# A change to a kernel

A Trainium2 kernel in raw Bass. Each change is traced through the code before it is run; then its result is given, and at the end why.

## The inputs

From the reference program:

~~~python
kernel_name = 'mk_perceiver_d1_seqx_r4_761e1c'
~~~

The reference program's inputs, by name, type and shape:

~~~text
x: float32 [2, 256, 256]
ctx_1024: float32 [2, 4096, 256]
L0_xattn_w_q: float32 [256, 256]
L0_xattn_w_kv: float32 [256, 32]
L0_xattn_w_concat: float32 [256, 256]
L0_attn_W_qkv: float32 [256, 3072]
L0_attn_b_qkv: float32 [3072]
L0_attn_W_out: float32 [1024, 256]
L0_attn_b_out: float32 [256]
L0_ffn_gate_w: float32 [16, 256]
L0_ffn_gate_bias: float32 [16]
L0_ffn_Wg: float32 [16, 128, 256]
L0_ffn_Wu: float32 [16, 128, 256]
L0_ffn_Wd: float32 [16, 256, 128]
L0_ffn_Ws_g: float32 [256, 256]
L0_ffn_Ws_u: float32 [256, 256]
L0_ffn_Ws_d: float32 [256, 256]
~~~

## The kernel

This version passes the check below. Parts that the changes do not touch are left out, as marked.

~~~python
from contextlib import ExitStack
import numpy as np
import concourse.bass as bass
from concourse import mybir
ALU = mybir.AluOpType
ACT = mybir.ActivationFunctionType
AX = mybir.AxisListType.X
F32 = mybir.dt.float32
BF16 = mybir.dt.bfloat16
I32 = mybir.dt.int32
F32R = mybir.dt.float32r
P = 128
B, L, D = 2, 256, 256
S = 4096
T = B * L // P
KD = D // P
XH, XD = 16, 16
KT = S // P
CW = 512
NCH = XH * L // CW
NBLK = CW // P
QUADS = KT // 4
VW = 32
AH, AD = 16, 64
DIM = AH * AD
NPAIR = AH // 2
AQ = KD * 2 * P
VG = 512
NCYC = NPAIR * B
E, I = 16, 128
NE = 2 + E
EU = KD * 2 * P
NG, TG, TOPK = 4, 2, 4
RU, RD, RG, RH = 4, 3, 3, 3
# ... lines 35 to 37 left out
FOR_EXP, FOR_MAX = slice(0, 64), slice(64, 128)
LEAD = NBLK + 1
SUMS_AT = 12
NPAIR_K = S // 1024
PRO = [("xT", 0), ("kv", 0, 0), ("qT", 0, 0), ("ks", 0, 0), ("ks", 0, 1), ("qs", 0), ("max", 0, 0, 0), ("max", 0, 1, 0),
# ... lines 43 to 47 left out
       ("qs", 5), ("rows", 0)]
LATER = [("kv", 1, 0), ("qs", 6), ("v", 1, 0), ("ks", 1, 0), ("ks", 1, 1), ("ks", 1, 2), ("ks", 1, 3), ("kv", 1, 1),
         ("qs", 7), ("ks", 1, 4), ("ks", 1, 5), ("ks", 1, 6), ("ks", 1, 7), ("v", 1, 1)]
NCHUNK = B * NCH
def placed():
# ... lines 53 to 55 left out
    for c in range(8, NCHUNK):
        at.setdefault((c - 2, 14), []).append(("qs", c))
    for g in range(1, NCHUNK):
        at.setdefault((g - 1, 30), []).append(("rows", g))
# ... lines 60 to 63 left out
AHEAD_OF = [(c, blk, kp) for c in range(1, NCHUNK) for blk in range(NBLK) for kp in range(NPAIR_K)][NPAIR_K:]
def pair_at(g, s):
    n = (g * KT + s) // 2
    return AHEAD_OF[n] if n < len(AHEAD_OF) else None
def turns():
    exp_turn, max_turn = {}, {}
    for what in PRO:
        ring = max_turn if what[0] == "max" else exp_turn
# ... lines 72 to 82 stand in the diff
EXP_TURN, MAX_TURN = turns()
CYCLES = [(p, b) for p in range(NPAIR - 2) for b in range(B)] + [(p, b) for b in range(B) for p in (NPAIR - 2, NPAIR - 1)]
CYCLE_OF = {pb: n for n, pb in enumerate(CYCLES)}
LAST_OF = [max(n for n, (p, b) in enumerate(CYCLES) if b == batch) for batch in range(B)]
def fills():
    at = {1: [("q", 1), ("v", 0, 2), ("k", 1), ("v", 0, 3)]}
# ... lines 89 to 100 left out
class Chain:
    def __init__(self, eng, sem):
        self.eng, self.sem, self.n, self.extra = eng, sem, 0, 0
# ... lines 104 to 109 left out
    def step(self, ins):
        self.n += 1
        ins.then_inc(self.sem, 1)
        self.eng.wait_ge(self.sem, self.extra + self.n)
def build(nc, x, ctxT, w_q, w_kv, w_cat, w_qk, w_v, b_qkv, w_out, b_out, gate_wT, gate_b, w_up, w_down, out):
    with ExitStack() as stack:
        def sb(name, shape, dt=F32):
            return stack.enter_context(nc.sbuf_tensor(name, shape, dt))
        def sem(name):
            return stack.enter_context(nc.semaphore(name))
        bank = [stack.enter_context(nc.psum_tensor(f"bank{i}", [P, 512], F32)) for i in range(4)]
        pairS = [stack.enter_context(nc.psum_tensor(f"pairS{i}", [P, 1024], F32)) for i in range(2)]
        ACC = bank[2]
# ... lines 123 to 129 stand in the diff
        xn = sb("xn", [P, T, D])
        xnT = sb("xnT", [P, KD, B * L])
        st6 = sb("st6", [P, T, 6])
        mv = sb("mv", [P, T, 2])
        rv = sb("rv", [P, T])
        ry = sb("ry", [P, T])
        rt = sb("rt", [P, T])
        wcat = sb("wcat", [P, KD, D])
        Pb = sb("Pb", [P, 4, 1024])
        O = sb("O", [P, T, D])
        wA = [sb(f"wA{i}", [P, AQ]) for i in range(2)]
        wO = [sb(f"wO{i}", [P, D]) for i in range(2)]
# ... lines 142 to 144 left out
        bqkv = sb("bqkv", [P, 3, NPAIR])
        bq8 = sb("bq8", [P, NPAIR])
        bo2 = sb("bo2", [1, 2, D])
        one_row = sb("one_row", [1, P])
        gwT = sb("gwT", [P, KD, E])
        gb = sb("gb", [P, E])
        cw = sb("cw", [P, T, NE])
        PT = Pb[:].rearrange("p a (c k) -> p (a c) k", k=512)
# ... lines 153 to 157 left out
        with ExitStack() as cross:
            def xb(name, shape, dt=F32):
                return cross.enter_context(nc.sbuf_tensor(name, shape, dt))
            identr = xb("identr", [P, P], F32R)
            ctx = [xb(f"ctx{i}", [P, KD, S // 2]) for i in range(2)]
            wq = xb("wq", [P, KD, D])
            wkv = xb("wkv", [P, KD, 2 * XD])
            kvh, kvl = xb("kvh", [P, 2, 512], F32R), xb("kvl", [P, 2, 512], F32R)
            qh, ql = xb("qh", [P, KD, B * L], F32R), xb("ql", [P, KD, B * L], F32R)
# ... lines 167 to 169 left out
            osum = xb("osum", [P, NBLK, XD + 1])
            kparts = [xb(f"kparts{b}", [P, S], F32R) for b in range(B)]
            qparts = xb("qparts", [P, B * XH * L], F32R)
            V = [xb(f"V{b}", [P, KT, VW]) for b in range(B)]
# ... lines 174 to 178 left out
        kTb = [sb(f"kTb{i}", [P, B * L]) for i in range(2)]
        wV = [sb(f"wV{i}", [P, KD * VG]) for i in range(2)]
        wVh, wVl = ([sb(f"{name}{i}", [P, KD * VG], F32R) for i in range(2)] for name in ("wVh", "wVl"))
        xh, xl = sb("xh", [P, KD, B * L], F32R), sb("xl", [P, KD, B * L], F32R)
        wAh, wAl = ([sb(f"{name}{i}", [P, AQ], F32R) for i in range(2)] for name in ("wAh", "wAl"))
        qb = [sb(f"qb{i}", [P, B * L]) for i in range(2)]
        vn = [sb(f"vn{i}", [P, T, VG]) for i in range(2)]
        wU = [sb(f"wU{i}", [P, EU]) for i in range(RU)]
        wD = [sb(f"wD{i}", [P, D]) for i in range(RD)]
        wUh, wUl = ([sb(f"{name}{i}", [P, EU], F32R) for i in range(RU)] for name in ("wUh", "wUl"))
        wDh, wDl = ([sb(f"{name}{i}", [P, D], F32R) for i in range(RD)] for name in ("wDh", "wDl"))
        hh, hl = ([sb(f"{name}{i}", [P, 512], F32R) for i in range(RH)] for name in ("hh", "hl"))
        x_in, wq_in, wkv_in = sem("x_in"), sem("wq_in"), sem("wkv_in")
        late_in = sem("late_in")
        ctx_in = [[sem(f"ctx_in{b}{s}") for s in range(2)] for b in range(B)]
# ... lines 194 to 199 stand in the diff
        wU_in = [sem(f"wU_in{i}") for i in range(RU)]
        wD_in = [sem(f"wD_in{i}") for i in range(RD)]
        out_done = sem("out_done")
        v_init, bq_done = sem("v_init"), sem("bq_done")
        ident_done, const_done = sem("ident_done"), sem("const_done")
        dve_chain, pool_chain = sem("dve_chain"), sem("pool_chain")
        ln_done, xnT_ps = sem("ln_done"), sem("xnT_ps")
        mparts_ready = sem("mparts_ready")
        pv_done = sem("pv_done")
        acc_saved, accT_ps = sem("acc_saved"), sem("accT_ps")
        o_done, oT_ps, oT_done, y_ps = sem("o_done"), sem("oT_ps"), sem("oT_done"), sem("y_ps")
        q_ps, k_ps, v_ps = sem("q_ps"), sem("k_ps"), sem("v_ps")
        q_moved, k_moved, v_moved = sem("q_moved"), sem("k_moved"), sem("v_moved")
        s_ps, s_max, s_exp, s_rcp, s_norm = sem("s_ps"), sem("s_max"), sem("s_exp"), sem("s_rcp"), sem("s_norm")
        pT_ps, pT_done, av_ps, aT_done, ao_ps = sem("pT_ps"), sem("pT_done"), sem("av_ps"), sem("aT_done"), sem("ao_ps")
        wO_used = sem("wO_used")
        gate_ps, cw_done, gate_exp = sem("gate_ps"), sem("cw_done"), sem("gate_exp")
        xh_done, xl_done = sem("xh_done"), sem("xl_done")
        wA_hi, wA_lo, wV_hi, wV_lo = sem("wA_hi"), sem("wA_lo"), sem("wV_hi"), sem("wV_lo")
        wU_hi, wU_lo, wD_hi, wD_lo, hT_hi, hT_lo = (sem(n) for n in ("wU_hi", "wU_lo", "wD_hi", "wD_lo",
                                                                     "hT_hi", "hT_lo"))
        up_ps, sil_done, hT_done, down_ps, down_read = (sem("up_ps"), sem("sil_done"), sem("hT_done"),
                                                        sem("down_ps"), sem("down_read"))
# ... lines 223 to 226 left out
        def _(sp):
# ... lines 228 to 236 left out
            for s in range(2):
                sp.wait_ge(exp_filled, EXP_TURN["kv", 0, s] + 1)
# ... lines 239 to 247 left out
            sp.dma_start(bqkv[:], b_qkv).then_inc(late_in, 16)
# ... lines 249 to 252 left out
            sp.wait_ge(exp_filled, EXP_TURN["kv", 1, 1] + 1)
# ... lines 254 to 287 left out
        def _(pool):
            ch = Chain(pool, pool_chain)
            TT, CP = nc.gpsimd.tensor_tensor, nc.gpsimd.tensor_copy
# ... lines 291 to 302 left out
            CP(identr[:], ident[:]).then_inc(pick_done, 1)
# ... lines 304 to 308 left out
            for c in range(NCHUNK):
# ... lines 310 to 312 left out
                if c >= 2:
                    pool.wait_ge(exp_filled, EXP_TURN["rows", c - 2] + 1)
# ... lines 315 to 361 left out
        def _(pe):
            mm, tr = nc.tensor.matmul, nc.tensor.transpose
            def batch_T(src, b, dst):
                for k in range(KD):
                    for t in range(2):
                        last = tr(dst[:, k * L + t * P:k * L + (t + 1) * P],
                                  src[:, 2 * b + t, k * P:(k + 1) * P], ident[:])
                return last
            def norm_batch_T(n, b, dst):
                pe.wait_ge(ln_done, n)
                batch_T(xn, b, dst).then_inc(xnT_ps, 1)
            known = [0, 0]
            def have(what):
                if EXP_TURN[what] + 1 > known[0]:
                    known[0] = EXP_TURN[what] + 1
                    pe.wait_ge(exp_free, known[0])
                if what in HALVED and HALVED.index(what) + 1 > known[1]:
                    known[1] = HALVED.index(what) + 1
                    pe.wait_ge(low_done, known[1])
            def exp_bank(what):
                n = EXP_TURN[what]
                if n >= 3:
                    have(AT_TURN[n - 3])
                return EXP[n % 3]
            def max_bank(what):
                n = MAX_TURN[what]
                if n >= 2:
                    pe.wait_ge(max_free, n - 1)
                return pairS[n % 2]
            def x_T(b):
                dst = exp_bank(("xT", b))
                pe.wait_ge(ln_done, b + 1)
                batch_T(xn, b, dst).then_inc(exp_filled, 1)
            def q_T(m, b):
                dst = exp_bank(("qT", m, b))
                if m == 0:
                    have(("xT", b))
                    if b == 0:
                        pe.wait_ge(wq_in, 16)
                for k in range(KD):
                    last = mm(dst[:, 0:L], wq[:, k, m * P:(m + 1) * P], xnT[:, k, b * L:(b + 1) * L],
                              start=(k == 0), stop=(k == KD - 1))
                last.then_inc(exp_filled, 1)
            def kv_proj(b, s):
                dst = exp_bank(("kv", b, s))
# ... lines 407 to 409 left out
                for k in range(KD):
                    for j in range(4):
                        last = mm(dst[32 * j:32 * j + 32, :], wkv[:, k, :],
                                  ctx[s][:, k, j * 512:(j + 1) * 512],
                                  start=(k == 0), stop=(k == KD - 1))
                last.then_inc(exp_filled, 1)
            def k_rows(b, t):
                dst, n, j = exp_bank(("ks", b, t)), 2 * b + t // 4, t % 4
                have(("kv", b, t // 4))
                if b + t == 0:
                    pe.wait_ge(pick_done, 1)
                mm(dst[:], pickK[0][:, j, :], kvh[:, n % 2, :], start=True, stop=False)
                mm(dst[:], pickK[1][:, j, :], kvl[:, n % 2, :], start=False, stop=True).then_inc(exp_filled, 1)
            def v_rows_of(b, s):
                dst, n = exp_bank(("v", b, s)), 2 * b + s
                have(("kv", b, s))
                for t in range(4):
                    cols = slice(t * P, (t + 1) * P)
                    mm(dst[:, cols], kvh[:, n % 2, cols], identr[:], start=True, stop=False)
                    last = mm(dst[:, cols], kvl[:, n % 2, cols], identr[:], start=False, stop=True)
                last.then_inc(exp_filled, 1)
            def q_rows(c):
                dst, b = exp_bank(("qs", c)), c // NCH
                for i in range(2):
                    h = 2 * (c % NCH) + i
                    have(("qT", h // 8, b))
                    src = slice(b * L, (b + 1) * L)
                    mm(dst[:, i * L:(i + 1) * L], pickQ[0][:, h % 8, :], qh[:, h // 8, src], start=True, stop=False)
                    last = mm(dst[:, i * L:(i + 1) * L], pickQ[1][:, h % 8, :], ql[:, h // 8, src],
                              start=False, stop=True)
                last.then_inc(exp_filled, 1)
            def max_rows(c):
                dst = exp_bank(("rows", c))
                pe.wait_ge(mparts_ready, c + 1)
                for i in range(NBLK):
                    last = mm(dst[0:98, i * P:(i + 1) * P], mparts[c % 2][:, i, :], identr[:], start=True, stop=True)
                last.then_inc(exp_filled, 1)
            turn_of = {"xT": x_T, "qT": q_T, "kv": kv_proj, "ks": k_rows, "v": v_rows_of, "qs": q_rows,
                       "rows": max_rows}
            def max_ready(c, blk, kp):
                for i in range(2):
                    have(("ks", c // NCH, 2 * kp + i))
                have(("qs", c))
                return max_bank(("max", c, blk, kp))
            def max_half(c, blk, kp, i, dst, rows):
                at, k = c * CW + blk * P, (2 * kp + i) * 512
                last = mm(dst[:, i * 512:(i + 1) * 512], qparts[rows, at:at + P],
# ... lines 457 to 467 stand in the diff
                cols = slice(side * L, (side + 1) * L)
                for j in range(4):
                    t = 4 * v + j
                    last = mm(ACC[32 * j:32 * j + 32, cols], V[g // NCH][:, t, :], PT[:, t % 8, cols],
                              start=(v == 0 and side == 0), stop=(v == QUADS - 1 and side == 1))
                if side:
                    last.then_inc(pv_done, 1)
            def sums(g, dst):
                pe.wait_ge(acc_saved, g + 1)
                for i in range(NBLK):
                    last = tr(dst[:, i * P:(i + 1) * P], accS[:, i * P:(i + 1) * P], ident[:])
# ... lines 479 to 488 stand in the diff
                pe.wait_ge(oT_done, b + 1)
# ... lines 490 to 496 stand in the diff
            for what in PRO:
                if what[0] == "max":
                    dst = max_ready(*what[1:])
                    for i in range(2):
                        max_half(*what[1:], i, dst, (FOR_EXP, FOR_MAX)[i])
                else:
                    turn_of[what[0]](*what[1:])
            pe.wait_ge(const_done, 1)
# ... lines 505 to 518 stand in the diff
                        have(("rows", g))
# ... lines 520 to 533 stand in the diff
                        if s >= 4:
                            weighted(g, s // 4 - 1, side)
                        elif g:
                            weighted(g - 1, QUADS - 1, side)
            G = NCHUNK
            PJ, SB, PTB, AOB, OUTB = [half[0], half[1]], [half[2], half[3]], XB[0], XB[1], [ACC, MISC]
            def project(dst, terms):
                for k in range(KD):
                    for n, (left, right) in enumerate(terms(k)):
                        last = mm(dst, left, right, start=(k == 0 and n == 0), stop=(k == KD - 1 and n == 2))
                return last
            def rows_of(p, which, dst, cols, done):
                def terms(k):
                    c = slice((k * 2 + which) * P, (k * 2 + which + 1) * P)
                    return ((wAh[p % 2][:, c], xh[:, k, cols]), (wAh[p % 2][:, c], xl[:, k, cols]),
                            (wAl[p % 2][:, c], xh[:, k, cols]))
                pe.wait_ge(wA_lo, p + 1)
                project(dst, terms).then_inc(done, 1)
            def values(what, dst):
                g, t = what[1:]
                tok = slice(t * P, (t + 1) * P)
                def terms(k):
                    c = slice(k * VG, (k + 1) * VG)
                    return ((xh[:, k, tok], wVh[g][:, c]), (xl[:, k, tok], wVh[g][:, c]), (xh[:, k, tok], wVl[g][:, c]))
                pe.wait_ge(wV_lo, g + 1)
                project(dst, terms).then_inc(v_ps, 1)
            def bank_moved(what):
                if what[0] == "v":
                    pe.wait_ge(v_moved, V_ORDER.index(what) + 1)
                else:
                    pe.wait_ge(q_moved if what[0] == "q" else k_moved, what[1] + 2)
            def fill(what):
# ... lines 566 to 568 left out
                if what[0] == "v":
                    values(what, PJ[n % 2])
                elif what[0] == "q":
                    rows_of(what[1], 0, PJ[n % 2], slice(0, B * L), q_ps)
                else:
                    rows_of(what[1], 1, PJ[n % 2], slice(0, B * L), k_ps)
            def attn_scores(n):
                p, b = CYCLES[n]
                moved = n + 1 if p == 0 else p + 2
                pe.wait_ge(q_moved, moved)
                pe.wait_ge(k_moved, moved)
                if n:
                    pe.wait_ge(s_exp, 2 * n)
                for hf in range(2):
                    q0 = b * L + hf * P
                    for h in range(2):
                        r = slice(64 * h, 64 * h + 64)
                        last = mm(SB[h][:, hf * L:(hf + 1) * L], qb[p % 2][r, q0:q0 + P],
                                  kTb[p % 2][r, b * L:(b + 1) * L], start=True, stop=True)
                        if hf:
                            last.then_inc(s_ps, 1)
            def attn_T(u):
                pe.wait_ge(s_norm, u + 1)
                if u:
                    pe.wait_ge(pT_done, u)
                for kt in range(2):
                    for hf in range(2):
                        last = tr(PTB[:, kt * L + hf * P:kt * L + (hf + 1) * P],
                                  sp_[:, u % 4, hf * L + kt * P:hf * L + (kt + 1) * P], ident[:])
                last.then_inc(pT_ps, 1)
            def attn_out(n):
                p, b = CYCLES[n]
                pe.wait_ge(pT_done, 2 * n + 2)
                pe.wait_ge(v_moved, V_ORDER.index(("v", p // 4, 2 * b + 1)) + 1)
                if p:
                    pe.wait_ge(aT_done, CYCLE_OF[p - 1, b] + 1)
                for kt in range(2):
                    for h in range(2):
                        r = slice(64 * h, 64 * h + 64)
                        c = (p % 4) * P + 64 * h
                        last = mm(AOB[r, b * L:(b + 1) * L], vn[p // 4][:, 2 * b + kt, c:c + 64],
                                  spT[:, h, kt * L:(kt + 1) * L], start=(kt == 0), stop=(kt == 1))
                last.then_inc(av_ps, 1)
            def out_product(n):
                p, b = CYCLES[n]
                pe.wait_ge(aT_done, n + 1)
                pe.wait_ge(wO_in[p % 2], 16 * (p // 2 + 1))
                for t in (2 * b, 2 * b + 1):
                    last = mm(OUTB[b][:, (t % 2) * D:(t % 2 + 1) * D], aT[p % 2][:, t * P:(t + 1) * P],
                              wO[p % 2][:], start=False, stop=False, skip_group_check=True)
                last.then_inc(wO_used, 1)
            def begin_out(o):
# ... lines 621 to 646 stand in the diff
            rows_of(0, 0, PJ[0][:, second], second, q_ps)
            rows_of(0, 1, PJ[1][:, second], second, k_ps)
            attn_scores(1)
            for what in FILLS[1]:
                fill(what)
            attn_out(0)
            for n in range(2, NCYC):
                attn_scores(n)
                attn_T(2 * n - 2)
# ... lines 656 to 658 left out
                attn_T(2 * n - 1)
# ... lines 660 to 664 left out
            attn_T(2 * n - 2)
            out_product(n - 2)
            attn_T(2 * n - 1)
            attn_out(n - 1)
            out_product(n - 1)
            GU, DB = [(half[0], half[1]), (half[2], half[3]), (bank[0], bank[1])], [ACC, MISC]
            def gate(b):
                for t in (2 * b, 2 * b + 1):
                    for k in range(KD):
                        for n, xt in enumerate((xh, xl)):
                            last = mm(ACC[:, t * E:(t + 1) * E], xt[:, k, t * P:(t + 1) * P].bitcast(F32), gwT[:, k, :],
                                      start=(k == 0 and n == 0), stop=(k == KD - 1 and n == 1))
                return last
            def up(e, cols=slice(0, B * L)):
# ... lines 679 to 681 left out
                for w, dst in enumerate(GU[e % RG]):
                    for k in range(KD):
                        c = slice((k * 2 + w) * P, (k * 2 + w + 1) * P)
                        for n, (wt, xt) in enumerate(((wUh, xh), (wUh, xl), (wUl, xh))):
                            last = mm(dst[:, cols], wt[e % RU][:, c], xt[:, k, cols],
                                      start=(k == 0 and n == 0), stop=(k == KD - 1 and n == 2))
                if cols.stop == B * L:
                    last.then_inc(up_ps, 1)
            def down(e):
# ... lines 691 to 694 left out
                for b in range(B):
# ... lines 696 to 699 left out
                    for t in (2 * b, 2 * b + 1):
                        for n, (ht, wt) in enumerate(((hh, wDh), (hh, wDl), (hl, wDh))):
                            last = mm(DB[b][:, (t % 2) * D:(t % 2 + 1) * D], ht[e % RH][:, t * P:(t + 1) * P],
                                      wt[e % RD][:], start=(n == 0 and e != 1 and t % 2 == 0),
                                      stop=(n == 2 and e != 0 and t % 2 == 1), skip_group_check=True)
                    last.then_inc(down_ps, 1)
            norm_batch_T(5, 0, ACC)
            pe.wait_ge(xl_done, 3)
            up(0, first)
            up(1, first)
            norm_batch_T(6, 1, MISC)
            up(2, first)
# ... lines 712 to 714 left out
            for e in range(RG):
                up(e, second)
# ... lines 717 to 721 left out
            down(NE - 1)
        @block.scalar
        def _(act):
            A = nc.scalar.activation
            def batch_move(b, src):
# ... lines 727 to 733 stand in the diff
                return EXP[n % 3][:]
            def x_move(b):
                batch_move(b, filled(("xT", b))).then_inc(exp_free, 1)
            def q_high(m, b):
                src = filled(("qT", m, b))
                A(qh[:, m, b * L:(b + 1) * L], src[:, 0:L], ACT.Copy).then_inc(exp_free, 1)
            def kv_high(b, s):
                src = filled(("kv", b, s))
                A(kvh[:, (2 * b + s) % 2, :], src, ACT.Copy).then_inc(exp_free, 1)
            def k_move_rows(b, t):
                src = filled(("ks", b, t))
                if b + t == 0:
                    act.wait_ge(dve_const, 1)
                A(kparts[b][:, t * 512:(t + 1) * 512], src, ACT.Identity, bias=ones_at[:, 0:1]).then_inc(exp_free, 1)
            def v_move_rows(b, s):
                src = filled(("v", b, s))
# ... lines 750 to 752 left out
                A(V[b][:, s * 16:(s + 1) * 16, 0:XD].rearrange("p (j t) c -> p j t c", t=4),
                  nat[:, :, :, XD:2 * XD], ACT.Copy).then_inc(exp_free, 1)
            def q_move_rows(c):
                src = filled(("qs", c))
                A(qparts[:, c * CW:(c + 1) * CW], src, ACT.Copy).then_inc(exp_free, 1)
            def max_move(c):
                src = filled(("rows", c))
                if c == NCHUNK - 1:
                    A(qparts[96:98, c * CW:(c + 1) * CW], src[96:98, :], ACT.Copy)
                A(qparts[32:34, c * CW:(c + 1) * CW], src[32:34, :], ACT.Copy).then_inc(exp_free, 1)
            move_of = {"xT": x_move, "qT": q_high, "kv": kv_high, "ks": k_move_rows, "v": v_move_rows,
# ... lines 764 to 770 stand in the diff
                if what[0] != "max":
                    move_of[what[0]](*what[1:])
            for g in range(NCHUNK):
                for s in range(KT):
                    for what in BETWEEN.get((g, s), ()):
# ... lines 776 to 791 stand in the diff
                A(vn[what[1]][:, what[2], :], src, ACT.Copy).then_inc(v_moved, 1)
            def fill_move(what):
                src = PJ[PJ_TURN[what] % 2]
                if what[0] == "q":
                    q_move(what[1], slice(0, B * L), what[1] + 2, src)
                elif what[0] == "v":
                    v_move(what, src)
            def exps(u):
# ... lines 800 to 802 left out
                for hf in range(2):
                    last = A(sp_[:, u % 4, hf * L:(hf + 1) * L], SB[u % 2][:, hf * L:(hf + 1) * L], ACT.Exp,
                             bias=smx[:, u % 4, hf:hf + 1], accum_out=sden[:, u % 4, hf:hf + 1])
                last.then_inc(s_exp, 1)
            def out_move(n):
# ... lines 808 to 811 left out
                cols = slice(b * L, (b + 1) * L)
                A(aT[p % 2][:, cols], XB[1][:, cols], ACT.Identity, bias=bqkv[:, 2, p:p + 1]).then_inc(aT_done, 1)
            def high_proj(p):
                act.wait_ge(wA_in[p % 2], 16 * (p // 2 + 1))
                act.wait_ge(k_ps, p if p >= 3 else 2)
                act.wait_ge(wA_lo, p - 1)
                A(wAh[p % 2][:], wA[p % 2][:], ACT.Copy).then_inc(wA_hi, 1)
            def high_up(e):
# ... lines 820 to 822 left out
                A(wUh[e % RU][:], wU[e % RU][:], ACT.Copy).then_inc(wU_hi, 1)
            def high_down(e):
                act.wait_ge(wD_in[e % RD], 16 * (e // RD + 1))
                if e >= RD:
                    act.wait_ge(down_ps, 2 * (e - RD) + 2)
                A(wDh[e % RD][:], wD[e % RD][:], ACT.Copy).then_inc(wD_hi, 1)
            def high_x(n, cols, src):
                act.wait_ge(xnT_ps, n)
# ... lines 831 to 847 stand in the diff
                if n >= 2:
                    out_move(n - 2)
                exps(2 * n)
                for what in now[:1 if n > 1 else 2]:
                    fill_move(what)
# ... lines 853 to 862 left out
            high_x(3, first, ACC[:])
            high_x(4, second, MISC[:])
            G = [half[0], half[2], bank[0][:]]
            def silu(e):
# ... lines 867 to 869 left out
                A(hsil[e % 2], G[e % RG], ACT.Silu).then_inc(sil_done, 1)
            def high_hidden(e):
# ... lines 872 to 874 left out
                A(hh[e % RH][:], hT[e % 2], ACT.Copy).then_inc(hT_hi, 1)
            act.wait_ge(gate_ps, 1)
            A(Pb[:, 3, 0:T * E], ACC[:, 0:T * E], ACT.Exp, scale=-1.0).then_inc(gate_exp, 1)
# ... lines 878 to 885 left out
        def _(dve):
            ch = Chain(dve, dve_chain)
            TT, TS, CP = nc.vector.tensor_tensor, nc.vector.tensor_scalar, nc.vector.tensor_copy
            STT = nc.vector.scalar_tensor_tensor
            def norm_begin(tiles):
# ... lines 891 to 897 left out
                ch.step(TS(rv[:, c], mv[:, c, 1], EPS, None, ALU.add))
                ch.step(TS(ry[:, c].bitcast(I32), rv[:, c].bitcast(I32), -0.5, RSQRT_MAGIC, ALU.mult, ALU.add))
            def norm_root(tiles, times):
                c = slice(tiles[0], tiles[-1] + 1)
                for _ in range(times):
                    ch.step(TT(rt[:, c], ry[:, c], ry[:, c], ALU.mult))
                    ch.step(STT(out=rt[:, c], in0=rt[:, c], scalar=-0.5, in1=rv[:, c], op0=ALU.mult, op1=ALU.mult))
                    ch.step(STT(out=ry[:, c], in0=rt[:, c], scalar=1.5, in1=ry[:, c], op0=ALU.add, op1=ALU.mult))
            def norm_end(tiles):
                for t in tiles:
                    ins = TS(xn[:, t, :], xs[:, t, :], mv[:, t, 0:1], ry[:, t:t + 1], ALU.subtract, ALU.mult)
                ins.then_inc(ln_done, 1)
            def layer_norm(tiles):
                norm_begin(tiles)
                norm_root(tiles, 3)
                norm_end(tiles)
            def add_batch(b, src):
                flat = xs[:].rearrange("p t d -> p (t d)")[:, b * 512:(b + 1) * 512]
# ... lines 916 to 926 stand in the diff
            def x_low(n, src):
                b = (n - 1) % 2
                cols = slice(b * L, (b + 1) * L)
                dve.wait_ge(xh_done, n)
                TT(xl[:, :, cols], src.rearrange("p (k n) -> p k n", k=KD), xh[:, :, cols].bitcast(F32), ALU.subtract
                   ).then_inc(xl_done, 1)
            def x_parts(src):
                dve.wait_ge(xnT_ps, 1)
                CP(xh[:, :, 0:L], src.rearrange("p (k n) -> p k n", k=KD)).then_inc(xh_done, 1)
                x_low(1, src)
            def low_part(what):
                n = EXP_TURN[what]
                if what[0] == "qT":
                    m, cols = what[1], slice(what[2] * L, (what[2] + 1) * L)
                    dst, high, src = ql[:, m, cols], qh[:, m, cols], EXP[n % 3][:, 0:L]
# ... lines 942 to 944 left out
                dve.wait_ge(exp_free, n + 1)
                TT(dst, src, high.bitcast(F32), ALU.subtract).then_inc(low_done, 1)
            def row_max(c, blk, kp):
                n = MAX_TURN["max", c, blk, kp]
                dve.wait_ge(max_filled, n + 1)
                nc.vector.reduce_max(mxp[:, c % 2 * NBLK + blk, kp:kp + 1], pairS[n % 2][:], AX).then_inc(max_free, 1)
                if (blk, kp) == (NBLK - 1, NPAIR_K - 1):
                    block_max(c, n)
            def block_max(c, n):
                dve.wait_ge(max_free, n + 1)
# ... lines 955 to 958 left out
            def sums_rows(g, src, done):
                b, c = g // NCH, g % NCH
                quarters = src.rearrange("p (i k c) -> p i c k", i=NBLK, k=4)
                ch.step(nc.vector.reduce_sum(osum[:], quarters[:, :, 0:XD + 1, :], AX))
                ch.step(nc.vector.reciprocal(oden[:], osum[:, :, XD]))
                den = oden[:].rearrange("p (h t o) -> p h t o", t=2, o=1)
                dst = O[:, 2 * b:2 * b + 2, c * 2 * XD:(c + 1) * 2 * XD].rearrange("p t (h d) -> p h t d", h=2)
                TT(dst, osum[:, :, 0:XD].rearrange("p (h t) d -> p h t d", t=2), den.broadcast_to([P, 2, 2, XD]),
                   ALU.mult).then_inc(done, 1)
            dve.wait_ge(x_in, 16)
            layer_norm(range(0, 2))
            for b in range(B):
                nc.vector.memset(V[b][:], 0.0).then_inc(v_init, 1)
                dve.wait_ge(v_init, 2 * b + 1)
                nc.vector.memset(V[b][:, :, XD:XD + 1], 1.0).then_inc(v_init, 1)
            dve.wait_ge(ident_done, 1)
            both = ident[:].rearrange("p (a c) -> p a c", a=2)[:, :, 32:34]
            nc.vector.tensor_reduce(out=ones_at[:], in_=both, op=ALU.add, axis=mybir.AxisListType.XY
# ... lines 977 to 979 left out
            for what in PRO:
                if what[0] == "max":
                    row_max(*what[1:])
                elif what in HALVED:
                    low_part(what)
            for g in range(NCHUNK):
                for s in range(KT):
                    if s == 2 and g == NCHUNK - 1:
                        oT_move()
                        for i in range(2):
                            high(wAh[i], wA[i], wA_in[i], wA_hi)
                        close(0)
# ... lines 992 to 1000 stand in the diff
                    for what in BETWEEN.get((g, s), ()):
                        if what in HALVED:
                            low_part(what)
                    if s % 2 == 0 and pair_at(g, s):
                        row_max(*pair_at(g, s))
            PJ, SB = [half[0], half[1]], [half[2], half[3]]
            def k_move(p, cols, n, src):
# ... lines 1008 to 1014 stand in the diff
                                        op=ALU.max, axis=AX, negate=True).then_inc(s_max, 1)
            def reciprocals(u):
                dve.wait_ge(s_exp, u + 1)
                nc.vector.reciprocal(srd[:, u % 4, :], sden[:, u % 4, :]).then_inc(s_rcp, 1)
            def pT_move(u):
                dve.wait_ge(pT_ps, u + 1)
                if u >= 2:
                    dve.wait_ge(av_ps, u // 2)
# ... lines 1023 to 1031 stand in the diff
            close(1)
            reciprocals(1)
# ... lines 1034 to 1040 stand in the diff
                    pT_move(2 * n - 2)
                row_max(2 * n + 1)
                reciprocals(2 * n)
                now = FILLS.get(n, ())
                for what in now[:1 if n > 1 else 4]:
                    if what[0] == "k":
                        k_move(what[1], slice(0, B * L), what[1] + 2, PJ[PJ_TURN[what] % 2])
                if n > 1:
                    pT_move(2 * n - 1)
                    for what in now[1:]:
                        if what[0] == "k":
                            k_move(what[1], slice(0, B * L), what[1] + 2, PJ[PJ_TURN[what] % 2])
# ... lines 1053 to 1055 left out
            add_batch(0, ACC[:])
# ... lines 1057 to 1063 left out
            add_batch(1, MISC[:])
# ... lines 1065 to 1068 left out
            dve.wait_ge(ln_done, 6)
            ch.step(TT(xs[:], xs[:], xn[:], ALU.add))
            x_low(4, MISC[:])
            U, DB = [half[1], half[3], bank[1][:]], [ACC, MISC]
# ... lines 1073 to 1077 left out
            def add_expert(e):
# ... lines 1079 to 1081 left out
                for t in range(T):
                    if t % 2 == 0:
                        dve.wait_ge(down_ps, 2 * e + t // 2 + 1)
                    ins = nc.vector.scalar_tensor_tensor(out=xs[:, t, :], in0=DB[t // 2][:, (t % 2) * D:(t % 2 + 1) * D],
                                                         scalar=cw[:, t, cw_e], in1=xs[:, t, :], op0=ALU.mult, op1=ALU.add)
# ... lines 1087 to 1092 left out
            ch.step(TS(sg, sg, 1.0, None, ALU.add))
# ... lines 1094 to 1096 left out
            ch.step(TT(c3, s3, gb[:].unsqueeze(1).broadcast_to([P, T, E]), ALU.add))
# ... lines 1098 to 1105 left out
            TT(gs, hi[:, :, 0], hi[:, :, 1], ALU.add)
            ch.step(TT(g2, hi, lo, ALU.add))
# ... lines 1108 to 1120 left out
            ch.step(TS(gr, gr, float(TG) - 0.5, None, ALU.is_lt))
# ... lines 1122 to 1126 left out
            ch.step(TS(pen, Pb[:, 3, 240:256], -1.0, BIG, ALU.add, ALU.mult))
# ... lines 1128 to 1155 left out
def kernel(x, ctx_1024, L0_xattn_w_q, L0_xattn_w_kv, L0_xattn_w_concat, L0_attn_W_qkv, L0_attn_b_qkv, L0_attn_W_out,
# ... lines 1157 to 1165 left out
    bqkv = a(L0_attn_b_qkv).reshape(3, NPAIR, P).transpose(2, 0, 1)
# ... lines 1167 to 1169 left out
        return np.stack([up(g), up(u)], axis=3).reshape(-1, P, KD * 2 * I)
# ... lines 1171 to 1189 left out
~~~

## The check

Each version is built for the chip and then run in the instruction-level simulator with its race detector on. The run must end, and the outputs must be finite and agree with the reference within bounds. A version can fail by a data race, a semaphore race, a deadlock, NaN or inf, wrong values, a read of memory that it has not written, or a refusal by the build. The simulator fills memory that was never written with NaN and refuses most reads of bytes that still belong to an earlier tile. The race detector takes semaphore waits and drains, with what follows from them, as order. Queue order serves between TensorE's matmuls and transposes, except in the row-tile case below; on another engine it does not order a compute instruction's write after an earlier compute instruction's read, whatever the distance. It also counts as data races, when nothing orders them, two engines on one PSUM bank and 32-partition quadrant, reads included; two matmuls from different row tiles of one tiling mode into one bank and quadrant; and two Pool instructions in which different Q7 cores both read or both write the same 16 partitions, the cores being counted from each operand's start partition. A wait on an engine's compute instruction covers its earlier compute instructions. Most reads of SBUF or PSUM bytes last written under another tensor's name are refused, padding included.

## Change 1, to the kernel above

~~~diff
--- before.py
+++ after.py
@@ -72,11 +72,12 @@
         ring[what] = len(ring)
     for g in range(NCHUNK):
         for s in range(KT):
-            if s == SUMS_AT and g:
+            if s == SUMS_AT and g and g < NCHUNK - 1:
                 max_turn["sums", g - 1] = len(max_turn)
             for what in BETWEEN.get((g, s), ()):
                 exp_turn[what] = len(exp_turn)
-            exp_turn["s", g, s] = len(exp_turn)
+            if g < NCHUNK - 1:
+                exp_turn["s", g, s] = len(exp_turn)
             if s % 2 == 0 and pair_at(g, s):
                 max_turn[("max", *pair_at(g, s))] = len(max_turn)
     return exp_turn, max_turn
@@ -123,7 +124,6 @@
         MISC = bank[3]
         EXP = [bank[0], bank[1], MISC]
         XB = [bank[0], bank[1]]
-        OFF = pairS[(MAX_TURN["sums", NCHUNK - 2] + 1) % 2]
         half = [pairS[0][:, 0:512], pairS[0][:, 512:1024], pairS[1][:, 0:512], pairS[1][:, 512:1024]]
         ident = sb("ident", [P, P])
         xs = sb("xs", [P, T, D])
@@ -194,6 +194,7 @@
         x1_in = sem("x1_in")
         exp_filled, exp_free = sem("exp_filled"), sem("exp_free")
         max_filled, max_free = sem("max_filled"), sem("max_free")
+        two_filled, two_free = sem("two_filled"), sem("two_free")
         low_done, pick_done = sem("low_done"), sem("pick_done")
         mneg_ready, dve_const = sem("mneg_ready"), sem("dve_const")
         wA_in, wV_in, wO_in = ([sem(f"{n}_in{i}") for i in range(2)] for n in ("wA", "wV", "wO"))
@@ -457,11 +458,16 @@
                           kparts[c // NCH][rows, k:k + 512], start=True, stop=True)
                 if i:
                     last.then_inc(max_filled, 1)
-            def scores(g, s, dst, rows):
-                mm(dst[:], kparts[g // NCH][rows, s * P:(s + 1) * P], qparts[rows, g * CW:(g + 1) * CW],
-                   start=True, stop=True).then_inc(exp_filled, 1)
+            def scores(g, s, dst, rows, done):
+                last = mm(dst, kparts[g // NCH][rows, s * P:(s + 1) * P], qparts[rows, g * CW:(g + 1) * CW],
+                          start=True, stop=True)
+                if done is not None:
+                    last.then_inc(done, 1)
             def weighted(g, v, side):
-                have(("s", g, 4 * v + 3))
+                if g < NCHUNK - 1:
+                    have(("s", g, 4 * v + 3))
+                else:
+                    pe.wait_ge(two_free, 2 * v + 2)
                 have(("v", g // NCH, v // 4))
                 if v == 0 and g:
                     pe.wait_ge(acc_saved, g)
@@ -479,10 +485,10 @@
                 return last
             def close_T(b):
                 if b == 0:
-                    pe.wait_ge(max_free, MAX_TURN["sums", NCHUNK - 2])
+                    have(("s", NCHUNK - 2, KT - 1))
                 else:
-                    pe.wait_ge(o_done, 1)
-                batch_T(O, b, OFF[:, 0:512] if b == 0 else bank[1]).then_inc(oT_ps, 1)
+                    pe.wait_ge(o_done, 2)
+                batch_T(O, b, bank[1] if b == 0 else half[1]).then_inc(oT_ps, 1)
             def close_product(b):
                 if b == 0:
                     pe.wait_ge(late_in, 16 * 6)
@@ -490,7 +496,7 @@
                 for t in range(2):
                     for k in range(KD):
                         tok = b * L + t * P
-                        last = mm((OFF[:, 512:1024] if b == 0 else MISC)[:, t * D:(t + 1) * D], xnT[:, k, tok:tok + P],
+                        last = mm((MISC if b == 0 else half[0])[:, t * D:(t + 1) * D], xnT[:, k, tok:tok + P],
                                   wcat[:, k, :], start=(k == 0), stop=(k == KD - 1))
                 last.then_inc(y_ps, 1)
             pe.wait_ge(ident_done, 1)
@@ -505,14 +511,16 @@
             pe.wait_ge(dve_const, 1)
             for g in range(NCHUNK):
                 for s in range(KT):
-                    if s == SUMS_AT and g:
+                    if s == SUMS_AT and g == NCHUNK - 1:
+                        sums(g - 1, bank[0]).then_inc(accT_ps, 1)
+                    elif s == SUMS_AT and g:
                         sums(g - 1, max_bank(("sums", g - 1))).then_inc(max_filled, 1)
                     if s == 2 and g == NCHUNK - 1:
                         close_T(0)
                     if s == 8 and g == NCHUNK - 1:
                         close_product(0)
                     if s == 20 and g == NCHUNK - 1:
-                        norm_batch_T(3, 0, OFF)
+                        norm_batch_T(3, 0, bank[1])
                     for what in BETWEEN.get((g, s), ()):
                         turn_of[what[0]](*what[1:])
                     if s == 0:
@@ -520,14 +528,18 @@
                     have(("ks", g // NCH, s // 4))
                     ahead = pair_at(g, s)
                     if g == NCHUNK - 1 and s % 2 == 0:
-                        here, there = exp_bank(("s", g, s)), exp_bank(("s", g, s + 1))
-                        scores(g, s, here, FOR_EXP)
-                        scores(g, s + 1, there, FOR_MAX)
+                        n, dst = s // 2, pairS[s // 2 % 2]
+                        if n >= 2:
+                            pe.wait_ge(two_free, n - 1)
+                        else:
+                            pe.wait_ge(max_free, len(MAX_TURN))
+                        scores(g, s, dst[:, 0:512], FOR_EXP, None)
+                        scores(g, s + 1, dst[:, 512:1024], FOR_MAX, two_filled)
                     elif g < NCHUNK - 1:
                         dst = exp_bank(("s", g, s))
                         if ahead and s % 2 == 0:
                             pair = max_ready(*ahead)
-                        scores(g, s, dst, FOR_EXP)
+                        scores(g, s, dst[:], FOR_EXP, exp_filled)
                         if ahead:
                             max_half(*ahead, s % 2, pair, FOR_MAX)
                     for side in (APART if g == NCHUNK - 1 else SIDES_AT[s // 4]).get(s % 4, ()):
@@ -621,26 +633,27 @@
                 mm(o[:], one_row[:], bo2[:].rearrange("o j n -> o (j n)"), start=True, stop=False,
                    skip_group_check=True)
             first, second = slice(0, L), slice(L, 2 * L)
-            pe.wait_ge(max_free, len(MAX_TURN))
             pe.wait_ge(xl_done, 1)
-            rows_of(0, 0, PJ[0][:, first], first, q_ps)
-            rows_of(0, 1, PJ[1][:, first], first, k_ps)
-            values(("v", 0, 0), SB[0])
+            pe.wait_ge(o_done, 1)
+            rows_of(0, 0, bank[0][:, first], first, q_ps)
+            rows_of(0, 1, bank[0][:, second], first, k_ps)
             for side in range(2):
                 weighted(G - 1, QUADS - 1, side)
-            values(("v", 0, 1), SB[1])
-            sums(G - 1, bank[0]).then_inc(accT_ps, 1)
+            pe.wait_ge(ln_done, 3)
+            values(("v", 0, 0), MISC[:])
+            sums(G - 1, half[0]).then_inc(accT_ps, 1)
+            values(("v", 0, 1), bank[1][:])
             begin_out(ACC)
             close_T(1)
-            pe.wait_ge(v_moved, 2)
             attn_scores(0)
             close_product(1)
             values(("v", 1, 0), bank[0][:])
-            values(("v", 1, 1), bank[1][:])
+            pe.wait_ge(v_moved, 1)
+            values(("v", 1, 1), MISC[:])
             pe.wait_ge(v_moved, 3)
             attn_T(0)
+            norm_batch_T(4, 1, bank[1])
             pe.wait_ge(v_moved, 4)
-            norm_batch_T(4, 1, bank[1])
             begin_out(MISC)
             attn_T(1)
             pe.wait_ge(xl_done, 2)
@@ -727,7 +740,7 @@
                 return A(xnT[:, :, b * L:(b + 1) * L], src.rearrange("p (k n) -> p k n", k=KD), ACT.Copy)
             def close_move(b):
                 act.wait_ge(oT_ps, b + 1)
-                batch_move(b, bank[1][:]).then_inc(oT_done, 1)
+                batch_move(b, half[1]).then_inc(oT_done, 1)
             def filled(what):
                 n = EXP_TURN[what]
                 act.wait_ge(exp_filled, n + 1)
@@ -764,7 +777,9 @@
                        "qs": q_move_rows, "rows": max_move}
             def sums_move(g):
                 act.wait_ge(pv_done, g * QUADS + QUADS)
-                if g:
+                if g == NCHUNK - 1:
+                    act.wait_ge(accT_ps, 1)
+                elif g:
                     act.wait_ge(max_filled, MAX_TURN["sums", g - 1] + 1)
                 A(accS[:], ACC[:], ACT.Copy).then_inc(acc_saved, 1)
             for what in PRO:
@@ -776,16 +791,21 @@
                         move_of[what[0]](*what[1:])
                     if s == 5 and g:
                         sums_move(g - 1)
-                    src, quad = filled(("s", g, s)), g * QUADS + s // 4
+                    quad = g * QUADS + s // 4
                     if s % 4 == 0 and quad >= 2:
                         act.wait_ge(pv_done, quad - 1)
-                    A(PT[:, s % 8, :], src, ACT.Exp, scale=1.0 / np.sqrt(XD)).then_inc(exp_free, 1)
+                    if g < NCHUNK - 1:
+                        A(PT[:, s % 8, :], filled(("s", g, s)), ACT.Exp, scale=1.0 / np.sqrt(XD)).then_inc(exp_free, 1)
+                    elif s % 2 == 0:
+                        act.wait_ge(two_filled, s // 2 + 1)
+                        A(PT[:, s % 8:s % 8 + 2, :], pairS[s // 2 % 2][:].rearrange("p (a k) -> p a k", a=2), ACT.Exp,
+                          scale=1.0 / np.sqrt(XD)).then_inc(two_free, 1)
             PJ, SB = [half[0], half[1]], [half[2], half[3]]
             def q_move(p, cols, n, src):
                 act.wait_ge(q_ps, n)
                 if p >= 2:
                     act.wait_ge(s_ps, 4 * p - 4)
-                A(qb[p % 2][:, cols], src[:, cols], ACT.Identity, bias=bq8[:, p:p + 1], scale=1.0 / np.sqrt(AD)
+                A(qb[p % 2][:, cols], src, ACT.Identity, bias=bq8[:, p:p + 1], scale=1.0 / np.sqrt(AD)
                   ).then_inc(q_moved, 1)
             def v_move(what, src):
                 act.wait_ge(v_ps, V_ORDER.index(what) + 1)
@@ -831,17 +851,17 @@
                 A(xh[:, :, cols], src.rearrange("p (k n) -> p k n", k=KD), ACT.Copy).then_inc(xh_done, 1)
             first, second = slice(0, L), slice(L, 2 * L)
             act.wait_ge(bq_done, 1)
-            q_move(0, first, 1, PJ[0])
+            q_move(0, first, 1, bank[0][:, first])
             sums_move(NCHUNK - 1)
-            v_move(("v", 0, 0), SB[0])
-            v_move(("v", 0, 1), SB[1])
+            v_move(("v", 0, 0), MISC[:])
+            v_move(("v", 0, 1), bank[1][:])
             close_move(1)
             exps(0)
             v_move(("v", 1, 0), bank[0][:])
             exps(1)
-            v_move(("v", 1, 1), bank[1][:])
+            v_move(("v", 1, 1), MISC[:])
             high_x(2, second, bank[1][:])
-            q_move(0, second, 2, PJ[0])
+            q_move(0, second, 2, PJ[0][:, second])
             high_proj(2)
             for n in range(1, NCYC):
                 now = FILLS.get(n, ())
@@ -916,11 +936,11 @@
                 ch.step(TT(flat, src, flat, ALU.add))
             def close(b):
                 dve.wait_ge(y_ps, b + 1)
-                add_batch(b, OFF[:, 512:1024] if b == 0 else MISC[:])
+                add_batch(b, MISC[:] if b == 0 else half[0])
                 layer_norm(range(2 * b, 2 * b + 2))
             def oT_move():
                 dve.wait_ge(oT_ps, 1)
-                CP(xnT[:, :, 0:L], OFF[:, 0:512].rearrange("p (k n) -> p k n", k=KD)).then_inc(oT_done, 1)
+                CP(xnT[:, :, 0:L], bank[1][:].rearrange("p (k n) -> p k n", k=KD)).then_inc(oT_done, 1)
             def high(dst, full, here, done):
                 dve.wait_ge(here, 16)
                 CP(dst[:], full[:]).then_inc(done, 1)
@@ -992,9 +1012,12 @@
                         for i in range(2):
                             high(wVh[i], wV[i], wV_in[i], wV_hi)
                     if s == 20 and g == NCHUNK - 1:
-                        x_parts(OFF[:, 0:512])
+                        x_parts(bank[1][:])
                         TS(bq8[:], bqkv[:, 0, :], 1.0 / np.sqrt(AD), None, ALU.mult).then_inc(bq_done, 1)
-                    if s == SUMS_AT and g:
+                    if s == SUMS_AT and g == NCHUNK - 1:
+                        dve.wait_ge(accT_ps, 1)
+                        sums_rows(g - 1, bank[0][:], o_done)
+                    elif s == SUMS_AT and g:
                         n = MAX_TURN["sums", g - 1]
                         dve.wait_ge(max_filled, n + 1)
                         sums_rows(g - 1, pairS[n % 2][:, 0:512], max_free)
@@ -1008,7 +1031,7 @@
                 dve.wait_ge(k_ps, n)
                 if p >= 2:
                     dve.wait_ge(s_ps, 4 * p - 4)
-                TS(kTb[p % 2][:, cols], src[:, cols], bqkv[:, 1, p:p + 1], None, ALU.add).then_inc(k_moved, 1)
+                TS(kTb[p % 2][:, cols], src, bqkv[:, 1, p:p + 1], None, ALU.add).then_inc(k_moved, 1)
             def row_max(u):
                 dve.wait_ge(s_ps, u + 1)
                 nc.vector.tensor_reduce(out=smx[:, u % 4, :], in_=SB[u % 2].rearrange("p (h k) -> p h k", h=2),
@@ -1023,9 +1046,9 @@
                 CP(spT[:, u % 2, :], XB[0][:]).then_inc(pT_done, 1)
             first, second = slice(0, L), slice(L, 2 * L)
             dve.wait_ge(late_in, 16 * 6)
-            k_move(0, first, 1, PJ[1])
-            dve.wait_ge(accT_ps, 1)
-            sums_rows(NCHUNK - 1, bank[0][:], o_done)
+            k_move(0, first, 1, bank[0][:, second])
+            dve.wait_ge(accT_ps, 2)
+            sums_rows(NCHUNK - 1, half[0], o_done)
             row_max(0)
             row_max(1)
             reciprocals(0)
@@ -1034,7 +1057,7 @@
             pT_move(0)
             x_low(2, bank[1][:])
             pT_move(1)
-            k_move(0, second, 2, PJ[1])
+            k_move(0, second, 2, PJ[1][:, second])
             for n in range(1, NCYC):
                 row_max(2 * n)
                 if n > 1:
~~~

### Trace

1. Hunks in order.
- `turns()`: for g = 15 (NCHUNK = 2·8 = 16) no `("s", g, s)` turns and no `("sums", 14)` max turn.
- `OFF` removed; semaphores `two_filled`, `two_free` added.
- `scores` takes a `done` semaphore; `weighted` waits `two_free` for g = 15.
- `close_T`: b = 0 into `bank[1]` after `have(("s", 14, 31))`; b = 1 into `half[1]` after `o_done` 2.
- `close_product`: b = 0 into `MISC`, b = 1 into `half[0]`.
- PE main loop: `sums(14)` into `bank[0]` on `accT_ps`; `norm_batch_T(3)` into `bank[1]`; last-chunk scores into both halves of `pairS[n % 2]`.
- PE tail: q into `bank[0][:, first]`, k into `bank[0][:, second]`; values into `MISC` and `bank[1]`; `sums(15)` into `half[0]`; `max_free` and `v_moved` 2 waits removed, others added.
- ACT: `close_move` from `half[1]`; `sums_move(15)` waits `accT_ps` 1; one Exp per pair; `q_move` takes a sliced source; new sources for q and v moves.
- DVE: `close`, `oT_move`, `x_parts`, `sums_rows` sources; `k_move` sliced, from `bank[0][:, second]`; `accT_ps` 2.

2. Turn tables. AHEAD_OF holds 15·16 − 4 = 236 pairs; `pair_at(14, s)` gives n = 224 + s//2, valid up to s = 23, and g = 15 gives n ≥ 240, none. `qs` is placed at g ≤ 13 and `rows` at g ≤ 14. The placing of LATER is left out. `have(("rows", 15))` still finds its key. No printed line looks up `("s", 15, s)` or `MAX_TURN["sums", 14]`: `sums_move(14)` uses `("sums", 13)`, which remains.

3. The pair ring. n runs 0..15. n = 0, 1: PE waits `max_free` ≥ `len(MAX_TURN)`; every max turn gives one DVE increment, all before chunk 15, so both `pairS` are free of DVE. n = 2 waits `two_free` 1 (Exp of pair 0); n = 15 waits 14 (pair 13, same tensor). ACT waits `two_filled` n+1, raised by the second matmul; the two row tiles write different banks. `weighted(15, v)` needs `two_free` 2v+2: v = 0 needs pairs 0, 1 (PT slots 0..3), v = 7 needs 16, the total. PT reuse: s = 4 waits `pv_done` 120, s = 8 waits 121, s = 28 waits 126; the Exp at s+2 follows the same sequencer wait. The Exp reads [128, 2, 512] fp32 across two banks, 1024 elements, inside ScalarE's PSUM limit.

4. `bank[1]` in chunk 15. `close_T(0)` waits on the last exp turn, which covers all ACT reads of the EXP ring. DVE low parts on the ring precede the max turns that `max_free` covered at s = 0. DVE `oT_move` reads after `oT_ps` 1. `norm_batch_T(3)` at s = 20 waits `ln_done` 3, raised in `close(0)` after `oT_move`, and PE also waited `oT_done` 1 at s = 8. `x_parts` reads after `xnT_ps` 1. The next writer, `values(("v",0,1))`, follows `pe.wait_ge(xl_done, 1)`, which covers both DVE reads.

5. `MISC` in chunk 15. `close_product(0)` writes at s = 8, after the same `have`. DVE `close(0)` reads after `y_ps` 1; `values(("v",0,0), MISC[:])` follows `pe.wait_ge(ln_done, 3)`. Ordered.

6. `bank[0]` in chunk 15. `sums(14)` at s = 12 waits `acc_saved` 15 (`sums_move(14)` at ACT s = 5), raises `accT_ps` to 1; DVE reads and raises `o_done` to 1. PE waits `o_done` 1 before the tail's q projection. `sums_move(15)` overwrites `accS` after `accT_ps` 1. A cycle? DVE at s = 2 blocks on `y_ps` 1 (PE s = 8, needing only `oT_done` 1); PE s = 12 needs nothing further from DVE; PE s = 20 needs `ln_done` 3, given by then. No cycle.

7. `bank[0]` in the tail. PE issues:
`rows_of(0, 0, bank[0][:, first], first, q_ps)` — columns 0..255, 6 matmuls (KD·3), `q_ps` → 1;
`rows_of(0, 1, bank[0][:, second], first, k_ps)` — columns 256..511, 6 matmuls, `k_ps` → 1.
Both cover 128 partitions of one 512-column bank. ACT runs `q_move(0, first, 1, bank[0][:, first])`, whose only wait for p = 0 is `act.wait_ge(q_ps, 1)`.
Is this read ordered against the k matmuls? They come after the `q_ps` increment, so that wait does not cover them. `rows_of` waits only `wA_lo` 1, already waited for the q call; PE first waits `q_moved` in `attn_scores(0)`, later. Could ACT's earlier waits cover the k matmuls? `two_filled` 16 is raised at s = 30, `pv_done` 126 in the main loop, both before the tail. `bq_done` 1 comes from DVE at s = 20, before DVE waits `k_ps`. `sums_move(15)`, whose `pv_done` 128 wait would cover them, comes after `q_move`. Nothing orders the ACT read and the PE write.
The Trainium skill, "PSUM — Partial Sum Buffer", states that two engines on one bank and quadrant collide even at disjoint columns. In the old code q and k went to `PJ[0]` and `PJ[1]`, two banks.

8. The same bank, second pair. DVE `k_move(0, first, 1, bank[0][:, second])` waits `late_in` and `k_ps` 1, with no `q_moved` wait for p = 0. The last ACT work that DVE's waits reach through PE is the Exp stream, before `q_move`. So the ACT read of columns 0..255 and the DVE read of 256..511 are unordered too, and the check counts read against read.

9. `half[0]`, `half[1]`. `sums(15)` writes `half[0]` after `weighted(15, 7)` waited `two_free` 16. DVE reads after `accT_ps` 2 and raises `o_done` to 2; `close_T(1)` and the later `close_product(1)` follow that wait. ACT reads `half[1]` after `oT_ps` 2; DVE's `close(1)` reads `half[0]` after `y_ps` 2. The second-half projections wait `xl_done` 2, raised after `close(1)` and after PE's `oT_done` 2. Clean.

10. Removed waits. `v_moved` 2 guarded `SB`, which values no longer write; the Exp reads of `pairS[1]` are covered by `two_free` 16. `values(("v",1,0), bank[0])` follows `q_moved` 1 and `k_moved` 1 in `attn_scores(0)`. `values(("v",1,1), MISC)` has `v_moved` 1; `norm_batch_T(4)` has `v_moved` 3, covering the read of `bank[1]`; `begin_out(MISC)` has 4. `close_T(0)` lost its `max_free` wait on O: it reads batch 0, last written by `sums_rows(7)`, and PE's `max_free` waits passed that turn from chunk 8 on.

11. Weighing. Steps 2 to 6, 9 and 10 close on printed waits, and the counts on the new semaphores match, so the build and chunk 15 should go through. The first fault met is step 7: ACT reading `bank[0]` while the k matmuls write it, unordered on every schedule; step 8 adds the ACT/DVE pair on that bank. The forecast is a PSUM bank conflict reported as a data race at the start of the tail.

Verdict before the run: it fails with a data race (chance of passing: 4 in 100).

### Result

The version failed with a data race.

~~~text
PsumBankConflict: PSUM bank conflict (core 0): Activation READ(bank0) and the earlier PE WRITE(bank0) both use PSUM bank 0, partitions 0-31, and nothing orders them: the earlier instruction is PE instruction #2364 and engine Activation is only synchronized with PE instructions through #2358.
Prior Instruction I-3778 :  PE Matmult out=[dt.float32@bank0_set+256:[[512, 128], [1, 256]]] in=[dt.float32r@xh_set+512:[[1024, 128], [1, 256]], dt.float32r@wAl0_set+384:[[512, 128], [1, 128]]] start_tensor_calc=False stop_tensor_calc=True tile_size=(128, 128) tile_position=(0, 0)  update:S[k_ps]++1
Current Instruction I-6371 : ACT Activation wait:S[q_ps]>=1 out=[dt.float32@qb0_set:[[512, 128], [1, 256]]] in=[dt.float32@bank0_set:[[512, 128], [1, 256]], dt.float32@bq8_set:[[8, 128], [1, 1]], 0.125, 0] func=ActivationFunctionType.Identity  update:S[q_moved]++1
~~~

## Trying a fix

Step 7 found this: PE instruction #2364, the sixth k matmul, writes bank 0 while Activation, synchronized through #2358 by `q_ps` 1, reads it. A repair must order that read after `k_ps` 1, and, for step 8's pair, the DVE read after `q_moved` 1.

~~~diff
--- before.py
+++ after.py
@@ -852,4 +852,5 @@
             first, second = slice(0, L), slice(L, 2 * L)
             act.wait_ge(bq_done, 1)
+            act.wait_ge(k_ps, 1)
             q_move(0, first, 1, bank[0][:, first])
             sums_move(NCHUNK - 1)
@@ -1047,4 +1048,5 @@
             first, second = slice(0, L), slice(L, 2 * L)
             dve.wait_ge(late_in, 16 * 6)
+            dve.wait_ge(q_moved, 1)
             k_move(0, first, 1, bank[0][:, second])
             dve.wait_ge(accT_ps, 2)
~~~

PE raises `k_ps` to 1 before any tail wait that needs ACT's q move, and ACT needs only `bq_done` 1 from DVE, given in chunk 15, so no cycle arises. The three accesses to `bank[0]` become a chain, and PE's next write there follows `q_moved` and `k_moved`. Later increments of both semaphores follow the counted ones. The remaining risk is a fault hidden behind this one, likely in a left-out wait. Chance of passing: 83 in 100.

The patched version passed the check.

The run confirms that with both waits the version passes; it was not run on a chip, and neither wait was tested alone, so the need for `q_moved` 1 rests on step 8. The patch cures the fault and keeps the new banks, but gives up two overlaps that the original's two banks allowed: ACT's q read with the k matmuls, and with DVE's k read. The try's "must" is too strong: by the printed waits, another repair, not run, would be `bank[1]` for k, with a `k_moved` wait before `values(("v", 0, 1), bank[1][:])`.

## Why change 1 failed

The rule that decides the case comes from the Trainium skill, "PSUM — Partial Sum Buffer": two engines that access one bank and quadrant at the same time collide even at disjoint columns. The check counts every such pair that nothing orders. In the original kernel `q_move` and `k_move` had the same waits but read `PJ[0]` and `PJ[1]`, separate banks.

On a chip (not run), an overlap would by that page raise `PSUM_COLLISION` and likely corrupt the q read.

The trace in hindsight. The forecast was right: step 7 decided it and named the reported pair. Its "`pv_done` 126 in the main loop" holds on recount: the last wait is at s = 28, where quad = 15·8 + 7 = 127 and the wait is for quad − 1. Step 2 rested on the left-out placing of LATER, step 3's PT reuse on the left-out `APART`, and the ordering of low parts in step 4 on the left-out PRO and LATER order. The message settles that the build passed and the run got past chunk 15's scores. Step 6's "needing only `oT_done` 1" is too strong: `close_product(0)` also waits `late_in` 16·6, and PE reaches s = 8 through `two_free` waits on ACT; the passing run shows that no cycle came of it. Step 8's pair was not reported; the patched version orders it.

To carry over. When a change puts two results into one PSUM bank, check that each reader is ordered, one way or the other, against every matmul into that bank and quadrant and every other engine's access to it, not just against the group that wrote its own columns.
